# Odd heads store the convolution kernel unsplit and are split into high and low parts on chip; the group store, strip load, splits and waits are rearranged around that

A Trainium2 kernel in raw Bass, reviewed for correctness before it was run.

## The reference

~~~python
import numpy as np
import jax
import jax.numpy as jnp
def _softmax(x, axis=-1):
    return jax.nn.softmax(x, axis=axis)
def _gelu(x):
    return jax.nn.gelu(x, approximate=True)
def _silu(x):
    return jax.nn.silu(x)
def _sigmoid(x):
    return jax.nn.sigmoid(x)
def _layernorm(x, axis=-1, eps=1e-05):
    m = jnp.mean(x, axis=axis, keepdims=True)
    v = jnp.var(x, axis=axis, keepdims=True)
    return (x - m) / jnp.sqrt(v + eps)
def _scatter_add(tgt, idx, src, axis=0):
    return tgt.at[idx].add(src)
def _segment_sum(src, seg, n):
    return jax.ops.segment_sum(src, seg, n)
kernel_name = 'mk_cond_resid_d2_seqx_r8_51c48e'
def setup_inputs(seed: int=0):
    np.random.seed(seed)
    _w = jnp.asarray
    def _rec_inputs():
        import jax
        import jax.numpy as jnp
        _rk = jax.random.key(seed)
        x = -0.0003929 + 0.9999 * jax.random.normal(jax.random.fold_in(_rk, 1), (128, 32, 512), jnp.float32)
        _lenS = 32 - jax.random.randint(jax.random.fold_in(_rk, 7), (128,), 0, max(1, 32 // 4) + 1, jnp.int32)
        _lenS2 = 32 - jax.random.randint(jax.random.fold_in(_rk, 8), (128,), 0, max(1, 32 // 4) + 1, jnp.int32)
        itok_B_78_3631 = jax.random.randint(jax.random.fold_in(_rk, 11), (128,), 78, 454, jnp.int32)
        itok_B_6_15 = jax.random.randint(jax.random.fold_in(_rk, 12), (128,), 6, 16, jnp.int32)
        return (x, itok_B_78_3631, itok_B_6_15)
    x, itok_B_78_3631, itok_B_6_15 = _rec_inputs()
    def _L0_cond_setup():
        import math
        import jax, jax.numpy as jnp
        import numpy as np
        B, H, N, L = (16, 32, 64, 512)
        DT_MIN, DT_MAX = (0.001, 0.1)
        def _get_kernel(log_dt, C, log_A_real, A_imag, length):
            dt = jnp.exp(log_dt)
            Cc = C[..., 0] + 1j * C[..., 1]
            A = -jnp.exp(log_A_real) + 1j * A_imag
            dtA = A * dt[:, None]
            Ct = Cc * (jnp.exp(dtA) - 1.0) / A
            P = dtA[:, :, None] * jnp.arange(length, dtype=jnp.float32)
            K = 2.0 * jnp.einsum('hn,hnl->hl', Ct, jnp.exp(P)).real
            return K
        key = jax.random.key(seed)
        ks = jax.random.split(key, 5)
        u = jax.random.normal(ks[0], (B, H, L), dtype=jnp.float32)
        log_dt = jax.random.uniform(ks[1], (H,), dtype=jnp.float32) * (math.log(DT_MAX) - math.log(DT_MIN)) + math.log(DT_MIN)
        C = jax.random.normal(ks[2], (H, N, 2), dtype=jnp.float32)
        log_A_real = jnp.log(0.5 * jnp.ones((H, N), dtype=jnp.float32))
        A_imag = math.pi * jnp.broadcast_to(jnp.arange(N, dtype=jnp.float32), (H, N))
        D = jax.random.normal(ks[3], (H,), dtype=jnp.float32)
        length = jax.random.randint(ks[4], (B,), 1, L + 1, dtype=jnp.int32)
        return {'u': u, 'log_dt': log_dt, 'C': C, 'log_A_real': log_A_real, 'A_imag': A_imag, 'D': D, 'length': length}
    _L0_cond_all = _L0_cond_setup()
    _L0_cond_in = {k: v for k, v in _L0_cond_all.items() if k in ('log_dt', 'C', 'log_A_real', 'A_imag', 'D')}
    del _L0_cond_all
    def _L1_cond_setup():
        import jax, jax.numpy as jnp
        import numpy as np
        B, S, D_IN, D_OUT = (4, 256, 512, 512)
        RANK, MAX_LORAS = (16, 32)
        key = jax.random.key(seed)
        ks = jax.random.split(key, 6)
        x = jax.random.normal(ks[0], (B, S, D_IN), dtype=jnp.float32)
        adapter_ids = jax.random.randint(ks[1], (B,), 0, MAX_LORAS)
        base_weight = jax.random.normal(ks[2], (D_OUT, D_IN), dtype=jnp.float32) * D_IN ** (-0.5)
        base_bias = jax.random.normal(ks[3], (D_OUT,), dtype=jnp.float32) * 0.01
        lora_A_w = jax.random.normal(ks[4], (MAX_LORAS, RANK, D_IN), dtype=jnp.float32) * D_IN ** (-0.5)
        lora_B_w = jax.random.normal(ks[5], (MAX_LORAS, D_OUT, RANK), dtype=jnp.float32) * RANK ** (-0.5)
        return {'x': x, 'adapter_ids': adapter_ids, 'base_weight': base_weight, 'base_bias': base_bias, 'lora_A_w': lora_A_w, 'lora_B_w': lora_B_w}
    _L1_cond_all = _L1_cond_setup()
    _L1_cond_in = {k: v for k, v in _L1_cond_all.items() if k in ('base_weight', 'base_bias', 'lora_A_w', 'lora_B_w')}
    del _L1_cond_all
    return {'x': x, 'itok_B_78_3631': itok_B_78_3631, 'itok_B_6_15': itok_B_6_15, 'L0_cond_log_dt': _L0_cond_in['log_dt'], 'L0_cond_C': _L0_cond_in['C'], 'L0_cond_log_A_real': _L0_cond_in['log_A_real'], 'L0_cond_A_imag': _L0_cond_in['A_imag'], 'L0_cond_D': _L0_cond_in['D'], 'L1_cond_base_weight': _L1_cond_in['base_weight'], 'L1_cond_base_bias': _L1_cond_in['base_bias'], 'L1_cond_lora_A_w': _L1_cond_in['lora_A_w'], 'L1_cond_lora_B_w': _L1_cond_in['lora_B_w']}
def reference(x, itok_B_78_3631, itok_B_6_15, L0_cond_log_dt, L0_cond_C, L0_cond_log_A_real, L0_cond_A_imag, L0_cond_D, L1_cond_base_weight, L1_cond_base_bias, L1_cond_lora_A_w, L1_cond_lora_B_w):
    import jax
    import jax.numpy as jnp
    def _L0_cond_ref(u, log_dt, C, log_A_real, A_imag, D, length):
        import math
        import jax, jax.numpy as jnp
        import numpy as np
        B, H, N, L = (16, 32, 64, 512)
        DT_MIN, DT_MAX = (0.001, 0.1)
        def _get_kernel(log_dt, C, log_A_real, A_imag, length):
            dt = jnp.exp(log_dt)
            Cc = C[..., 0] + 1j * C[..., 1]
            A = -jnp.exp(log_A_real) + 1j * A_imag
            dtA = A * dt[:, None]
            Ct = Cc * (jnp.exp(dtA) - 1.0) / A
            P = dtA[:, :, None] * jnp.arange(length, dtype=jnp.float32)
            K = 2.0 * jnp.einsum('hn,hnl->hl', Ct, jnp.exp(P)).real
            return K
        Bq, Hq, Lq = u.shape
        K = _get_kernel(log_dt, C, log_A_real, A_imag, Lq)
        n = 2 * Lq
        kf = jnp.fft.rfft(K, n=n)
        uf = jnp.fft.rfft(u, n=n)
        y = jnp.fft.irfft(uf * kf[None], n=n)[..., :Lq]
        y = y + u * D[:, None]
        mask = (jnp.arange(Lq)[None, :] < length[:, None]).astype(u.dtype)
        return y * mask[:, None, :]
    def _L1_cond_ref(x, adapter_ids, base_weight, base_bias, lora_A_w, lora_B_w):
        import jax, jax.numpy as jnp
        import numpy as np
        B, S, D_IN, D_OUT = (4, 256, 512, 512)
        RANK, MAX_LORAS = (16, 32)
        result = jnp.einsum('bsd,od->bso', x, base_weight) + base_bias
        A = lora_A_w[adapter_ids]
        Bw = lora_B_w[adapter_ids]
        h = jnp.einsum('bsd,brd->bsr', x, A)
        lora_out = jnp.einsum('bsr,bor->bso', h, Bw)
        result = result + lora_out
        return result.astype(x.dtype)
    x = x + _L0_cond_ref(x, L0_cond_log_dt, L0_cond_C, L0_cond_log_A_real, L0_cond_A_imag, L0_cond_D, itok_B_78_3631)
    x = x + _L1_cond_ref(x, itok_B_6_15, L1_cond_base_weight, L1_cond_base_bias, L1_cond_lora_A_w, L1_cond_lora_B_w)
    return x
_drawn_inputs = setup_inputs
def setup_inputs(seed=0):
    import zlib
    import numpy as np
    out = dict(_drawn_inputs(seed))
    spreads = {'L0_cond_log_A_real': (-0.6931471824645996, 0.2)}
    factors = {'L1_cond_base_bias': 8.0}
    for name, (base, spread) in spreads.items():
        noise = np.random.default_rng([zlib.crc32(name.encode()), seed]).standard_normal(out[name].shape)
        drawn = base * np.exp(spread * noise) if base else spread * noise
        out[name] = jnp.asarray(drawn.astype(out[name].dtype))
    for name, factor in factors.items():
        out[name] = (out[name] * factor).astype(out[name].dtype)
    return out
~~~

## The kernel before

This version passed the check below.

Parts that the change does not touch are left out, as marked.

~~~python
import math
from contextlib import ExitStack
import concourse.bass as bass
from concourse import mybir
F32 = mybir.dt.float32
F32R = mybir.dt.float32r
I32 = mybir.dt.int32
ALU = mybir.AluOpType
ACT = mybir.ActivationFunctionType
P = 128
NB, NH, L = 128, 32, 512
NS = 64
LC = L // P
AD, R = 32, 16
NA, NC = 16, 32
NL = NA + NC
BT = P // NH
NT = NB // BT
BR = BT * R
PAD = P + L
assert NA * NC == L and 2 * NS == P and 2 * BR == P
INV_2PI = 1 / (2 * math.pi)
TWO_PI_HI = 6.28125
TWO_PI_LO = 2 * math.pi - TWO_PI_HI
TURN = 6.283185
SMALL_TURN = 6.283184
ROUND = 1.5 * 2.0 ** 23
# ... lines 28 to 30 left out
GROUPS = ((0, 4), (4, 8), (8, 16), (16, 24), (24, 32))
G = 8
NG = len(GROUPS)
XS = 4
ZS = 4
KS = 2
XP = 2
XT = 4
TS = 2
BS = XS
OS = XS
AHEAD = 6
EARLY = NH - 2
NW = 4
PRE = 8
X_AT = {3: 8, 5: 9, 7: 10, 9: 11, 11: 12, 13: 13, 15: 14, 17: 15}
A_AT, W_AT = 5, 12
SPLIT_B, SPLIT_A, SPLIT_W = 7, 11, 18
K_AFTER = {2: 0, 3: 7, 4: 14}
STEPS_AT = {3: (4, 5, 6, 7, 8, 9), 4: (11, 12, 13, 14, 15, 16)}
QA = 2
BC = AD * R // NW
assert BC == P and NW == LC == XT and EARLY % XS == TS
def build(nc, x_conv, x_tile, params, table, d_row, length, ids_all, w_t, bias, a_t, b_rows, row_of, out):
    ctx = ExitStack()
    with ctx:
        def sb(name, shape, dt=F32):
            return ctx.enter_context(nc.sbuf_tensor(name, shape, dt))
        def pb(name, shape):
            return ctx.enter_context(nc.psum_tensor(name, shape, F32))
        def sem(name):
            return ctx.enter_context(nc.semaphore(name))
        k_pad = nc.dram_tensor("k_pad", (NH, 2, PAD), F32, kind="Internal").ap()
        b_tab = nc.dram_tensor("b_tab", (2 * AD * R, L), F32, kind="Internal").ap()
# ... lines 65 to 107 left out
        b_idx = sb("b_idx", [P, NT], I32)
        ag = sb("ag", [P, TS, LC, 2, BT, R], F32R)
        own = sb("own", [BR, NH, BT])
        bias_sb = sb("bias_sb", [P, L])
        x_t = sb("x_t", [P, XT, L])
        h_b = sb("h_b", [BR, TS, 2 * P])
        h_s = sb("h_s", [BR, TS, 2 * P])
        h_m = sb("h_m", [BR, TS, P])
        h_hi = sb("h_hi", [P, TS, P], F32R)
        h_lo = sb("h_lo", [P, TS, P], F32R)
        b_hl = strip[:, :, 0, :]
        o_sb = a_raw[:, :, :].rearrange("p a k -> p (a k)").rearrange("p (s l) -> p s l", s=OS)
        k_ps = pb("k_ps", [P, KS, L])
        z_ps = pb("z_ps", [P, ZS, L])
        y_ps = pb("y_ps", [P, TS, L])
        h_ps = z_ps
        par_in, table_in, d_in, len_in, ids_in = (sem(n) for n in ("par_in", "table_in", "d_in", "len_in", "ids_in"))
        w_in, a_in, b_in, bias_in, row_in = (sem(n) for n in ("w_in", "a_in", "b_in", "bias_in", "row_in"))
        x_landed = [sem(f"x_landed{n}") for n in range(NH // XP)]
        strip_landed = [sem(f"strip_landed{s}") for s in range(XS)]
        xt_landed = [sem(f"xt_landed{s}") for s in range(XT)]
        b_landed = [sem(f"b_landed{s}") for s in range(BS)]
        stored = [sem(f"stored{s}") for s in range(OS)]
        tab_hi_stored, tab_lo_stored = sem("tab_hi_stored"), sem("tab_lo_stored")
        k_stored, pad_stored = sem("k_stored"), sem("pad_stored")
        pool_step, dve_step = sem("pool_step"), sem("dve_step")
        pos_ready, zeroed, eye_ready, own_ready = (sem(n) for n in ("pos_ready", "zeroed", "eye_ready", "own_ready"))
        ea_ready, zr_ready, th_ready, den_ready, m_ready, rec_ready = (
            sem(n) for n in ("ea_ready", "zr_ready", "th_ready", "den_ready", "m_ready", "rec_ready"))
        scaled, exponents, mags, angle_ready, cs_ready, phased = (
            sem(n) for n in ("scaled", "exponents", "mags", "angle_ready", "cs_ready", "phased"))
        reduced, sines_ready, factors, k_done, k_hi_done, k_lo_done = (
            sem(n) for n in ("reduced", "sines_ready", "factors", "k_done", "k_hi_done", "k_lo_done"))
        conv_done, z_masked = sem("conv_done"), sem("z_masked")
        x1_done, x1_early, xhi_early, xlo_early = (sem(n) for n in ("x1_done", "x1_early", "xhi_early", "xlo_early"))
        xc_hi_done, xc_lo_done = sem("xc_hi_done"), sem("xc_lo_done")
        w_eye, w_hi_done, w_split = sem("w_eye"), sem("w_hi_done"), sem("w_split")
        a_hi_done, a_split, ids_ready = sem("a_hi_done"), sem("a_split"), sem("ids_ready")
        gathered, act_gathered, idx_ready = (sem(n) for n in ("gathered", "act_gathered", "idx_ready"))
        xhi_done, xlo_done, tab_hi, tab_lo = sem("xhi_done"), sem("xlo_done"), sem("tab_hi"), sem("tab_lo")
        h_done, hb_done, hs_done, h2_done, hm_done, hhi_done, hlo_done = (
            sem(n) for n in ("h_done", "hb_done", "hs_done", "h2_done", "hm_done", "hhi_done", "hlo_done"))
        base_done, y_done, o_done = sem("base_done"), sem("y_done"), sem("o_done")
        def in_chunks(a):
            return a.rearrange("p (c n) -> p c n", c=LC)
        def z_rows(t, h0=0, h1=NH):
            return z_all[:, h0:h1, :, bass.ds(t * BT, BT)].rearrange("p h c b -> p c h b")
        def by_head(a, h0=0, h1=NH):
            return a.rearrange("p c (h b) -> p c h b", b=BT)[:, :, h0:h1, :]
        block = ctx.enter_context(nc.Block())
        @block.sync
        def _(sp):
            def load_x(n):
                sp.dma_start(z_all[:, n * XP:(n + 1) * XP, :, :].rearrange("p h c b -> p h (c b)"),
                             x_conv[:, n * XP:(n + 1) * XP, :]).then_inc(x_landed[n], 16)
            sp.dma_start(par[:, :, :], params).then_inc(par_in, 16)
            sp.dma_start(tab[:, :], table).then_inc(table_in, 16)
            sp.dma_start(d_sb[:, :], d_row).then_inc(d_in, 16)
            load_x(0)
            load_x(1)
            sp.wait_ge(zeroed, 1)
            sp.dma_start(k_pad[:, :, 0:P].rearrange("h e p -> (h e) p"), zero[:, :]).then_inc(pad_stored, 16)
            sp.dma_start(x_t[:, :, :], b_rows).then_inc(b_in, 16)
            sp.dma_start(len_sb[:, :], length.to_broadcast((P, NB))).then_inc(len_in, 16)
            for n in range(2, PRE):
                load_x(n)
            def load_strip(h, s):
                src = bass.AP(tensor=k_pad.tensor, offset=k_pad.offset + 2 * h * PAD + 1,
                              ap=[[1, P], [PAD, 2], [1, L]])
                sp.dma_start(strip[:, s, :, :].bitcast(F32), src).then_inc(strip_landed[s], 16)
            sp.wait_ge(pad_stored, 16)
            for h in range(NH):
                for k, (h0, h1) in enumerate(GROUPS):
                    if h == h0:
                        sp.wait_ge(k_stored, 16 * (k + 1))
                if h >= XS:
                    sp.wait_ge(conv_done, h + 1 - XS)
                load_strip(h, h % XS)
                if h in X_AT:
                    load_x(X_AT[h])
                if h == 3:
                    sp.dma_start(ids[:, :], ids_all).then_inc(ids_in, 16)
                    sp.dma_start(row_c[:, :], row_of).then_inc(row_in, 16)
                if h == A_AT:
                    sp.dma_start(a_raw[:, :, :], a_t).then_inc(a_in, 16)
                if h == W_AT:
                    sp.dma_start(w_sb[:, :, :], w_t).then_inc(w_in, 16)
                    sp.dma_start(bias_sb[:, :], bias.to_broadcast((P, L))).then_inc(bias_in, 16)
                if h == 14:
                    sp.wait_ge(tab_hi, NW)
                    sp.dma_start(b_tab[0:AD * R, :].rearrange("(n p) l -> p n l", p=P),
                                 w_hi[:, :, :].bitcast(F32)).then_inc(tab_hi_stored, 16)
                if h == 16:
                    sp.wait_ge(tab_lo, NW)
                    sp.dma_start(b_tab[AD * R:2 * AD * R, :].rearrange("(n p) l -> p n l", p=P),
                                 w_lo[:, :, :].bitcast(F32)).then_inc(tab_lo_stored, 16)
            def load_x_tile(t, s):
                sp.dma_start(x_t[:, s, :], x_tile[t]).then_inc(xt_landed[s], 16)
            def store(t, s):
                sp.wait_ge(o_done, t + 1)
                rows_of = out.rearrange("(t b h) l -> t h b l", b=BT, h=NH)[bass.ds(t, 1), :, :, :]
                sp.dma_start(rows_of.rearrange("o h b l -> (o h) b l"), o_sb[:, s, :]).then_inc(stored[s], 16)
            def pass_tile(t, s):
                sp.wait_ge(xlo_done, t + (1 - XT))
                load_x_tile(t, s % XT)
                if not isinstance(t, int) or t >= AHEAD:
# ... lines 214 to 216 left out
            for t in range(XT, 2 * OS):
                pass_tile(t, t)
            with sp.Fori(2, NT // OS) as lap:
                for s in range(OS):
                    pass_tile(lap * OS + s, s)
            for t in range(NT - AHEAD, NT):
                store(t, t % OS)
            for s in range(OS):
                sp.wait_ge(stored[s], 16 * (NT // OS))
        @block.gpsimd
        def _(pool):
            steps = [0]
            def link(ins):
                steps[0] += 1
                ins.then_inc(pool_step, 1)
                pool.wait_ge(pool_step, steps[0])
            g = nc.gpsimd
            g.memset(zero[:, :], 0.0).then_inc(zeroed, 1)
            link(g.memset(row0[:, :], 0.0))
            g.memset(row0[:, 0:1], 1.0).then_inc(zeroed, 1)
            link(g.memset(eye[:, :], 0.0))
            g.affine_select(out=eye[:, :], in_=eye[:, :], compare_op=ALU.not_equal, fill=1.0,
                            base=0, pattern=[[-1, P]], channel_multiplier=1).then_inc(eye_ready, 1)
            pool.wait_ge(eye_ready, 1)
            ai = par[:, 1, :]
            def twice(a):
                return a.unsqueeze(1).to_broadcast((P, 2, NH))
            pool.wait_ge(par_in, 16)
            pool.wait_ge(table_in, 16)
            link(g.tensor_scalar(par[:, 3:5, :], par[:, 3:5, :], tab[:, NL:NL + 1], None, ALU.mult))
            link(g.tensor_tensor(sm[:, 1, :], ai, ai, ALU.mult))
            link(g.tensor_tensor(sm[:, 6:8, :], par[:, 4:6, :], twice(ai), ALU.mult))
            pool.wait_ge(ea_ready, 1)
            link(g.tensor_tensor(sm[:, 0, :], ea[:, :], ea[:, :], ALU.mult))
            link(g.tensor_tensor(sm[:, 2, :], sm[:, 0, :], sm[:, 1, :], ALU.add))
            g.tensor_scalar(sm[:, 2, :], sm[:, 2, :], 0.5, None, ALU.mult).then_inc(den_ready, 1)
            pool.wait_ge(den_ready, 1)
            link(g.tensor_tensor(sm[:, 4:6, :], par[:, 2:4, :], twice(ea[:, :]), ALU.mult))
            link(g.tensor_tensor(sm[:, 4, :], sm[:, 4, :], sm[:, 6, :], ALU.subtract))
            g.tensor_tensor(sm[:, 5, :], sm[:, 5, :], sm[:, 7, :], ALU.add).then_inc(m_ready, 1)
            pool.wait_ge(m_ready, 1)
            pool.wait_ge(rec_ready, 1)
            g.tensor_tensor(sm[:, 4:6, :], sm[:, 4:6, :], twice(sm[:, 3, :]), ALU.mult).then_inc(scaled, 1)
            pool.wait_ge(scaled, 1)
            g.iota(pos, pattern=[[P, LC], [0, NB]], base=0, channel_multiplier=1).then_inc(pos_ready, 1)
            link(g.memset(own[:, :, :], 1.0))
            link(g.affine_select(out=own[:, :, :], in_=own[:, :, :], compare_op=ALU.is_ge, fill=0.0, base=0,
                                 pattern=[[0, NH], [-R, BT]], channel_multiplier=1))
            g.affine_select(out=own[:, :, :], in_=own[:, :, :], compare_op=ALU.is_ge, fill=0.0, base=R - 1,
                            pattern=[[0, NH], [R, BT]], channel_multiplier=-1).then_inc(own_ready, 1)
            pool.wait_ge(own_ready, 1)
            link(g.memset(h_lo[BR:P, :, :].bitcast(F32), 0.0))
            for n in range(NW):
                pool.wait_ge(tab_hi, n + 1)
                g.tensor_tensor(w_lo[:, n, :], x_t[:, n, :], w_hi[:, n, :].bitcast(F32),
                                ALU.subtract).then_inc(tab_lo, 1)
            for n in range(NW):
                part = slice(n * AD // NW, (n + 1) * AD // NW)
                pool.wait_ge(a_hi_done, n + 1)
                g.tensor_tensor(a_hl[:, part, 1, :], a_raw[:, part, :], a_hl[:, part, 0, :].bitcast(F32),
                                ALU.subtract).then_inc(a_split, 1)
            pool.wait_ge(w_in, 16)
            for c in range(LC):
                d = w_sb[:, c, c * P:(c + 1) * P]
                g.tensor_tensor(d, d, eye[:, :], ALU.add).then_inc(w_eye, 1)
            pool.wait_ge(w_eye, LC)
            pool.wait_ge(tab_lo_stored, 16)
            for n in range(LC):
                pool.wait_ge(w_hi_done, n + 1)
                g.tensor_tensor(w_lo[:, n, :], w_sb[:, n, :], w_hi[:, n, :].bitcast(F32),
                                ALU.subtract).then_inc(w_split, 1)
            def gather(t, s):
                for q in range(QA, BT):
                    i = pool.value_load(ids[0:1, t * BT + q:t * BT + q + 1], min_val=0, max_val=AD - 1)
                    src = a_hl[:, bass.ds(i, 1), :, :].bitcast(F32).rearrange("p o e (c r) -> p (o e) c r", c=LC)
                    last = g.tensor_copy(ag[:, s, :, :, q, :].rearrange("p c e r -> p e c r"), src)
                last.then_inc(gathered, 1)
            def gather_b(t):
                g.indirect_dma_start(out=b_hl[:, t % BS, :].bitcast(F32), out_offset=None, in_=b_tab,
                                     in_offset=bass.IndirectOffsetOnAxis(ap=b_idx[:, t:t + 1], axis=0)
                                     ).then_inc(b_landed[t % BS], 16)
            pool.wait_ge(tab_hi_stored, 16)
            pool.wait_ge(idx_ready, 1)
            pool.wait_ge(ids_ready, 1)
            pool.wait_ge(a_split, NW)
            pool.wait_ge(w_split, NW)
            for t in range(NT):
                if t >= TS:
                    pool.wait_ge(h_done, t + (1 - TS))
                gather(t, t % TS)
                if t < BS:
                    pool.wait_ge(conv_done, NH - BS + t + 1)
                else:
                    pool.wait_ge(y_done, t + (1 - BS))
                gather_b(t)
        @block.scalar
        def _(act):
            def split_x(h):
                act.wait_ge(x_landed[h // XP], 16)
                if h >= XS:
                    act.wait_ge(conv_done, h + 1 - XS)
                act.activation(xp[:, h % XS, :, 0, :], z_all[:, h, :, :], ACT.Copy).then_inc(xc_hi_done, 1)
            def magnitudes(n, h0, h1):
                act.wait_ge(exponents, n)
                act.activation(mag[:, h0:h1, :], mag[:, h0:h1, :], ACT.Exp).then_inc(mags, 1)
            def group_sines(k):
                n = GROUPS[k][1] - GROUPS[k][0]
                act.wait_ge(reduced, k + 1)
                act.activation(sines[:, 0:n, :], xx[:, 0:n, :], ACT.Sin, scale=TURN).then_inc(sines_ready, 1)
            def group_store(k):
                (h0, h1), s = GROUPS[k], k % KS
                n = h1 - h0
                act.wait_ge(k_done, k + 1)
                if k >= KS:
                    act.wait_ge(k_stored, 16 * (k + 1 - KS))
                act.activation(k_sb[:, s, 0:n, 0, :], k_ps[0:NA, s, 0:n * NC].rearrange("a (h c) -> a h c", c=NC),
                               ACT.Copy).then_inc(k_hi_done, 1)
                act.wait_ge(k_hi_done, k + 1)
                act.wait_ge(k_lo_done, k + 1)
                if k >= 1:
                    act.wait_ge(k_stored, 16 * k)
                act.dma_start(k_pad[h0:h1, :, P:PAD].rearrange("h e (a c) -> a (h e) c", a=NA),
                              k_sb[:, s, 0:n, :, :].bitcast(F32).rearrange("a h e c -> a (h e) c")
                              ).then_inc(k_stored, 16)
            act.wait_ge(par_in, 16)
            act.activation(ea[:, :], par[:, 0, :], ACT.Exp).then_inc(ea_ready, 1)
            split_x(0)
            split_x(1)
            act.wait_ge(zr_ready, 1)
            act.activation(th[:, :], zr[:, :], ACT.Tanh, scale=0.5).then_inc(th_ready, 1)
            magnitudes(1, 0, GROUPS[1][1])
            act.wait_ge(angle_ready, 1)
            act.activation(cs[:, :, :], cs_x[:, :, :], ACT.Sin, scale=SMALL_TURN).then_inc(cs_ready, 1)
            group_sines(0)
            split_x(2)
            split_x(3)
            group_store(0)
            group_sines(1)
            magnitudes(2, GROUPS[1][1], NH)
            group_store(1)
            group_sines(2)
            for h in range(XS, NH):
                for k, last in K_AFTER.items():
                    if h == last + XS:
                        group_store(k)
                split_x(h)
                for k, at in STEPS_AT.items():
                    if h == at[3]:
                        group_sines(k)
                if SPLIT_B <= h < SPLIT_B + NW:
                    n = h - SPLIT_B
                    act.wait_ge(b_in, 16)
                    act.activation(w_hi[:, n, :], x_t[:, n, :], ACT.Copy).then_inc(tab_hi, 1)
                if SPLIT_A <= h < SPLIT_A + NW:
                    n = h - SPLIT_A
                    part = slice(n * AD // NW, (n + 1) * AD // NW)
                    act.wait_ge(a_in, 16)
                    act.activation(a_hl[:, part, 0, :], a_raw[:, part, :], ACT.Copy).then_inc(a_hi_done, 1)
                if SPLIT_W <= h < SPLIT_W + LC:
                    n = h - SPLIT_W
                    act.wait_ge(w_eye, LC)
                    act.wait_ge(tab_hi_stored, 16)
                    act.activation(w_hi[:, n, :], w_sb[:, n, :], ACT.Copy).then_inc(w_hi_done, 1)
            def gather(t, s):
                for q in range(QA):
                    i = act.value_load(ids[0:1, bass.ds(t * BT + q, 1)], min_val=0, max_val=AD - 1)
                    src = a_hl[:, bass.ds(i, 1), :, :].bitcast(F32).rearrange("p o e (c r) -> p (o e) c r", c=LC)
                    for e in range(2):
                        last = act.activation(ag[:, s, :, e, q, :], src[:, e, :, :], ACT.Copy)
                last.then_inc(act_gathered, 1)
            def x1_hi(t, s, first):
                act.wait_ge(x1_done, t + 1)
                if not first:
                    act.wait_ge(base_done, t + (1 - XS))
                act.activation(xp[:, s % XS, :, 0, :], in_chunks(x_t[:, s % XT, :]), ACT.Copy).then_inc(xhi_done, 1)
            def h_down(t, b):
                act.wait_ge(h_done, t + 1)
                act.activation(h_b[:, b, :], h_ps[BR:P, b, 0:2 * P], ACT.Copy).then_inc(hb_done, 1)
            def h_rounded(t, b, first):
                act.wait_ge(hm_done, t + 1)
                if not first:
                    act.wait_ge(y_done, t + (1 - TS))
                for o in (0, BR):
                    act.activation(h_hi[o:o + BR, b, :], h_m[:, b, :], ACT.Copy).then_inc(hhi_done, 1)
            def step(i, s):
                known, b = isinstance(i, int), (s + 1) % TS
                if not known or i + 3 < NT:
                    x1_hi(i + 3, s + 3, known and i + 3 < XS)
                h_down(i + 1, b)
                if not known or i + 3 < NT:
                    gather(i + 3, b)
                h_rounded(i + 1, b, known and i + 1 < TS)
            act.wait_ge(ids_ready, 1)
            act.wait_ge(a_split, NW)
            act.wait_ge(x1_early, 1)
            act.activation(by_head(xp[:, 0, :, 0, :], 0, EARLY), by_head(in_chunks(x_t[:, 0, :]), 0, EARLY),
                           ACT.Copy).then_inc(xhi_early, 1)
            gather(0, 0)
            act.wait_ge(x1_done, 1)
            act.activation(by_head(xp[:, 0, :, 0, :], EARLY, NH), by_head(in_chunks(x_t[:, 0, :]), EARLY, NH),
                           ACT.Copy).then_inc(xhi_done, 1)
            gather(1, 1)
            h_down(0, 0)
# ... lines 420 to 431 left out
        def _(dve):
# ... lines 433 to 437 left out
            V = nc.vector
# ... lines 439 to 462 left out
            def small_angles():
                k, a = an[:, 0, :], an[:, 1, :]
                link(V.tensor_scalar(k, zi[:, :], INV_2PI, ROUND, ALU.mult, ALU.add))
                link(V.tensor_scalar(k, k, -ROUND, None, ALU.add))
                link(V.scalar_tensor_tensor(a, k, -TWO_PI_HI, zi[:, :], ALU.mult, ALU.add))
                link(V.scalar_tensor_tensor(a, k, -TWO_PI_LO, a, ALU.mult, ALU.add))
                link(V.tensor_scalar(cs_x[:, 1, :], a, INV_2PI, None, ALU.mult))
                link(V.tensor_scalar(k, cs_x[:, 1, :], -0.25, None, ALU.is_lt))
                V.scalar_tensor_tensor(cs_x[:, 0, :], k, -0.25, cs_x[:, 1, :], ALU.add, ALU.add).then_inc(angle_ready, 1)
            turn = cs_x[:, 1, :]
            def coefficients():
                dve.wait_ge(th_ready, 1)
                link(V.tensor_scalar(ez[:, 0, :], th[:, :], -1.0, 1.0, ALU.mult, ALU.add))
                link(V.reciprocal(ez[:, 1, :], ez[:, 0, :]))
                link(V.scalar_tensor_tensor(ez[:, 2, :], th[:, :], 1.0, ez[:, 1, :], ALU.add, ALU.mult))
                dve.wait_ge(cs_ready, 1)
                dve.wait_ge(scaled, 1)
                link(V.tensor_tensor(cs[:, :, :], cs[:, :, :], ez[:, 2, :].unsqueeze(1).to_broadcast((P, 2, NH)), ALU.mult))
                link(V.tensor_scalar(cs[:, 0, :], cs[:, 0, :], 1.0, None, ALU.add))
                link(V.tensor_tensor(cs_m[:, 0:2, :], cs[:, :, :], sm[:, 4, :].unsqueeze(1).to_broadcast((P, 2, NH)),
                                     ALU.mult))
                link(V.tensor_tensor(cs_m[:, 2:4, :], cs[:, :, :], sm[:, 5, :].unsqueeze(1).to_broadcast((P, 2, NH)),
                                     ALU.mult))
                link(V.tensor_tensor(ct[:, 0, :], cs_m[:, 0, :], cs_m[:, 3, :], ALU.add))
                link(V.tensor_tensor(ct[:, 1, :], cs_m[:, 2, :], cs_m[:, 1, :], ALU.subtract))
            def k_low(k):
                n, s = GROUPS[k][1] - GROUPS[k][0], k % KS
                dve.wait_ge(k_hi_done, k + 1)
                V.tensor_tensor(k_sb[:, s, 0:n, 1, :], k_ps[0:NA, s, 0:n * NC].rearrange("a (h c) -> a h c", c=NC),
                                k_sb[:, s, 0:n, 0, :].bitcast(F32), ALU.subtract).then_inc(k_lo_done, 1)
            def group(k):
                (h0, h1), s = GROUPS[k], k % KS
                n = h1 - h0
                u, v, x = uu[:, 0:n, :], vv[:, 0:n, :], xx[:, 0:n, :]
                lag = tab[:, 0:NL].unsqueeze(1).to_broadcast((P, n, NL))
                def wide(a, m):
                    return a[:, h0:h1].unsqueeze(2).to_broadcast((P, n, m))
                def turns():
                    link(V.tensor_tensor(u[:, :, NA:NA + NL], wide(turn, NL), lag, ALU.mult))
                def phases():
                    c = u[:, :, 2 * NA:NA + NL]
                    V.tensor_scalar(u[:, :, 0:NA], u[:, :, NA:2 * NA], -0.25, None, ALU.add).then_inc(phased, 1)
                    V.tensor_scalar(c, c, tab[:, NL + 1:NL + 2], None, ALU.add).then_inc(phased, 1)
                    dve.wait_ge(phased, 2 * (k + 1))
                def whole():
                    link(V.tensor_scalar(v, u, ROUND, -ROUND, ALU.add, ALU.add))
                def fraction():
                    if k:
                        dve.wait_ge(sines_ready, k)
                    V.tensor_tensor(x, u, v, ALU.subtract).then_inc(reduced, 1)
                def multiply():
                    dve.wait_ge(sines_ready, k + 1)
                    if k >= KS:
                        dve.wait_ge(k_done, k + 1 - KS)
                    link(V.tensor_tensor(gg[:, s, 0:n, :], sines[:, 0:n, 0:NA], wide(ct[:, 0, :], NA), ALU.mult))
                    link(V.tensor_tensor(g2[:, 0:n, :], sines[:, 0:n, NA:2 * NA], wide(ct[:, 1, :], NA), ALU.mult))
                    link(V.tensor_tensor(gg[:, s, 0:n, :], gg[:, s, 0:n, :], g2[:, 0:n, :], ALU.add))
                def scale():
                    dve.wait_ge(mags, 1 if k < 2 else 2)
                    V.tensor_tensor(gg[:, s, 0:n, :], gg[:, s, 0:n, :], mag[:, h0:h1, 0:NA], ALU.mult).then_inc(factors, 1)
                    V.tensor_tensor(ee[:, s, 0:n, :], sines[:, 0:n, 2 * NA:NA + NL], mag[:, h0:h1, NA:NL],
                                    ALU.mult).then_inc(factors, 1)
                return [turns, phases, whole, fraction, multiply, scale]
            def adapter_ids():
                dve.wait_ge(ids_in, 16)
# ... lines 528 to 534 left out
                V.tensor_scalar(b_idx[:, :], ids[:, NB:NB + NT], float(R), row_c[:, :], ALU.mult,
                                ALU.add).then_inc(idx_ready, 1)
            def masks():
                dve.wait_ge(pos_ready, 1)
# ... lines 539 to 541 left out
            def remainder(h):
                dve.wait_ge(xc_hi_done, h + 1)
                V.tensor_tensor(xp[:, h % XS, :, 1, :], z_all[:, h, :, :], xp[:, h % XS, :, 0, :].bitcast(F32),
                                ALU.subtract).then_inc(xc_lo_done, 1)
            def head(h, b0=0, b1=NB):
                dve.wait_ge(conv_done, h + 1)
# ... lines 548 to 594 left out
            def x1_of(t, s, lap):
                dve.wait_ge(xt_landed[s % XT], 16 * (lap + 1))
                xt = by_head(in_chunks(x_t[:, s % XT, :]))
                V.tensor_tensor(xt, xt, z_rows(t), ALU.add).then_inc(x1_done, 1)
            def x1_remainder(t, s):
                dve.wait_ge(xhi_done, t + 1)
                V.tensor_tensor(xp[:, s % XS, :, 1, :], in_chunks(x_t[:, s % XT, :]),
                                xp[:, s % XS, :, 0, :].bitcast(F32), ALU.subtract).then_inc(xlo_done, 1)
            def h_masked(t, b):
                dve.wait_ge(hb_done, t + 1)
                V.tensor_tensor(h_s[:, b, :], h_ps[0:BR, b, 0:2 * P], h_b[:, b, :], ALU.add).then_inc(hs_done, 1)
                dve.wait_ge(hs_done, t + 1)
                V.tensor_tensor(h_s[:, b, 0:P], h_s[:, b, 0:P], h_s[:, b, P:2 * P], ALU.add).then_inc(h2_done, 1)
                dve.wait_ge(h2_done, t + 1)
                V.tensor_tensor(h_m[:, b, :], h_s[:, b, 0:P], own[:, :, :].rearrange("p h b -> p (h b)"),
                                ALU.mult).then_inc(hm_done, 1)
            def h_remainder(t, b):
                dve.wait_ge(hhi_done, 2 * t + 2)
                V.tensor_tensor(h_lo[0:BR, b, :], h_m[:, b, :], h_hi[0:BR, b, :].bitcast(F32),
                                ALU.subtract).then_inc(hlo_done, 1)
            def step(i, s, lap):
                known = isinstance(i, int)
                def there(t):
                    return not known or 0 <= t < NT
                if there(i - 1):
# ... lines 620 to 622 left out
                    V.tensor_tensor(o_sb[:, (s - 1) % OS, :], y_ps[:, (s - 1) % TS, :], bias_sb[:, :],
                                    ALU.add).then_inc(o_done, 1)
                if there(i + 4):
                    x1_of(i + 4, s + 4, lap + (s + 4) // XT)
# ... lines 627 to 632 left out
            def part_of_x1(h0, h1, done):
                xt = by_head(in_chunks(x_t[:, 0, :]), h0, h1)
                V.tensor_tensor(xt, xt, z_rows(0, h0, h1), ALU.add).then_inc(done, 1)
            def part_of_remainder(h0, h1, done):
                V.tensor_tensor(by_head(xp[:, 0, :, 1, :], h0, h1), by_head(in_chunks(x_t[:, 0, :]), h0, h1),
                                by_head(xp[:, 0, :, 0, :].bitcast(F32), h0, h1), ALU.subtract).then_inc(done, 1)
            for h in range(NH - XS, EARLY):
                head(h)
# ... lines 641 to 667 left out
            for i in range(NT - 2 * OS + 1, NT + 1):
                step(i, i % OS, i // OS)
        @block.tensor
        def _(pe):
            def keep_warm(n):
                for _ in range(n):
                    nc.tensor.matmul(y_ps[:, 0, :], xp[:, 0, 0, 0, :], xp[:, 0, :, 0, :], start=True, stop=True)
            def group(k):
                (h0, h1), s = GROUPS[k], k % KS
                pe.wait_ge(factors, 2 * (k + 1))
                if k >= KS:
                    pe.wait_ge(k_lo_done, k + 1 - KS)
                for i in range(h1 - h0):
                    nc.tensor.matmul(k_ps[0:NA, s, i * NC:(i + 1) * NC], gg[:, s, i, :], ee[:, s, i, :],
                                     start=(i == 0), stop=False)
                nc.tensor.matmul(k_ps[0:NA, s, 0:(h1 - h0) * NC:NC], row0[:, :], d_sb[:, h0:h1],
                                 start=False, stop=True).then_inc(k_done, 1)
            def head(h):
                pe.wait_ge(strip_landed[h % XS], 16 * (h // XS + 1))
                pe.wait_ge(xc_lo_done, h + 1)
                if h >= ZS:
                    pe.wait_ge(z_masked, h + 1 - ZS)
                terms = [(m, t, e) for m in range(LC) for t, e in ((0, 0), (0, 1), (1, 0))]
                for n, (m, t, e) in enumerate(terms):
                    last = nc.tensor.matmul(z_ps[:, h % ZS, m * P:L], strip[:, h % XS, t, m * P:(m + 1) * P],
                                            xp[:, h % XS, 0:LC - m, e, :], start=(n == 0), stop=(n == len(terms) - 1))
                last.then_inc(conv_done, 1)
            pe.wait_ge(d_in, 16)
            pe.wait_ge(zeroed, 2)
            group(0)
            pe.wait_ge(xc_hi_done, 1)
            keep_warm(6)
            group(1)
# ... lines 701 to 706 left out
            def tile_h(t, s, first):
                pe.wait_ge(gathered, t + 1)
                pe.wait_ge(act_gathered, t + 1)
                pe.wait_ge(xlo_done, t + 1)
                if not first:
                    pe.wait_ge(hs_done, t + (1 - TS))
                for c in range(LC):
                    last = nc.tensor.matmul(h_ps[:, s % TS, 0:2 * P],
                                            ag[:, s % TS, c, :, :, :].rearrange("p e b r -> p (e b r)"),
                                            xp[:, s % XS, c, :, :].rearrange("p e n -> p (e n)"),
                                            start=(c == 0), stop=(c == LC - 1))
                last.then_inc(h_done, 1)
            def tile_base(t, s, first):
                if not first:
                    pe.wait_ge(o_done, t + (1 - TS))
                terms = [(c, e, w) for c in range(LC) for e, w in ((0, w_hi), (0, w_lo), (1, w_hi))]
                for n, (c, e, w) in enumerate(terms):
# ... lines 724 to 726 left out
            def tile_b(t, s, lap):
                b = s % TS
                pe.wait_ge(b_landed[s % BS], 16 * (lap + 1))
                pe.wait_ge(hlo_done, t + 1)
                nc.tensor.matmul(y_ps[:, b, :], h_hi[:, b, :], b_hl[:, s % BS, :], start=False, stop=False)
                nc.tensor.matmul(y_ps[:, b, :], h_lo[:, b, :], b_hl[:, s % BS, :],
                                 start=False, stop=True).then_inc(y_done, 1)
            pe.wait_ge(z_masked, EARLY)
            pe.wait_ge(w_split, NW)
            pe.wait_ge(xlo_early, 1)
            tile_h(0, 0, True)
            for t in range(TS):
# ... lines 739 to 756 left out
def kernel(**inputs):
# ... lines 758 to 790 left out
    args = [nc.dram_tensor(k, a.shape, mybir.dt.from_np(a.dtype), kind="ExternalInput").ap()
            for k, a in arrays.items()]
    args.append(nc.dram_tensor("out", (NB * NH, L), F32, kind="ExternalOutput").ap())
# ... lines 794 to 797 left out
~~~

## The change

The version reduces the traffic of the Toeplitz strips. Even heads still read a rounded high part and a remainder from `k_pad`. Odd heads store the fp32 kernel once, load one strip of it into `strip[:, s, 1, :]`, have the scalar engine round it into `strip[:, s, 0, :]`, and have GpSimd subtract in place to leave the remainder. GpSimd's table, adapter and weight splits are woven between the strip splits so that neither engine waits out of order.

~~~diff
--- before.py
+++ after.py
@@ -137,8 +137,10 @@
         scaled, exponents, mags, angle_ready, cs_ready, phased = (
             sem(n) for n in ("scaled", "exponents", "mags", "angle_ready", "cs_ready", "phased"))
         reduced, sines_ready, factors, k_done, k_hi_done, k_lo_done = (
             sem(n) for n in ("reduced", "sines_ready", "factors", "k_done", "k_hi_done", "k_lo_done"))
+        k_cleared, k_raw_done, s_hi_done, strip_split = (
+            sem(n) for n in ("k_cleared", "k_raw_done", "s_hi_done", "strip_split"))
         conv_done, z_masked = sem("conv_done"), sem("z_masked")
         x1_done, x1_early, xhi_early, xlo_early = (sem(n) for n in ("x1_done", "x1_early", "xhi_early", "xlo_early"))
         xc_hi_done, xc_lo_done = sem("xc_hi_done"), sem("xc_lo_done")
         w_eye, w_hi_done, w_split = sem("w_eye"), sem("w_hi_done"), sem("w_split")
@@ -171,8 +173,12 @@
             sp.dma_start(len_sb[:, :], length.to_broadcast((P, NB))).then_inc(len_in, 16)
             for n in range(2, PRE):
                 load_x(n)
             def load_strip(h, s):
+                if h % 2:
+                    src = bass.AP(tensor=k_pad.tensor, offset=k_pad.offset + 2 * h * PAD + 1, ap=[[1, P], [1, L]])
+                    sp.dma_start(strip[:, s, 1, :].bitcast(F32), src).then_inc(strip_landed[s], 16)
+                    return
                 src = bass.AP(tensor=k_pad.tensor, offset=k_pad.offset + 2 * h * PAD + 1,
                               ap=[[1, P], [PAD, 2], [1, L]])
                 sp.dma_start(strip[:, s, :, :].bitcast(F32), src).then_inc(strip_landed[s], 16)
             sp.wait_ge(pad_stored, 16)
@@ -231,8 +237,9 @@
                 ins.then_inc(pool_step, 1)
                 pool.wait_ge(pool_step, steps[0])
             g = nc.gpsimd
             g.memset(zero[:, :], 0.0).then_inc(zeroed, 1)
+            g.memset(k_sb[:, :, :, :, :].bitcast(F32), 0.0).then_inc(k_cleared, 1)
             link(g.memset(row0[:, :], 0.0))
             g.memset(row0[:, 0:1], 1.0).then_inc(zeroed, 1)
             link(g.memset(eye[:, :], 0.0))
             g.affine_select(out=eye[:, :], in_=eye[:, :], compare_op=ALU.not_equal, fill=1.0,
@@ -265,27 +272,38 @@
             g.affine_select(out=own[:, :, :], in_=own[:, :, :], compare_op=ALU.is_ge, fill=0.0, base=R - 1,
                             pattern=[[0, NH], [R, BT]], channel_multiplier=-1).then_inc(own_ready, 1)
             pool.wait_ge(own_ready, 1)
             link(g.memset(h_lo[BR:P, :, :].bitcast(F32), 0.0))
-            for n in range(NW):
-                pool.wait_ge(tab_hi, n + 1)
-                g.tensor_tensor(w_lo[:, n, :], x_t[:, n, :], w_hi[:, n, :].bitcast(F32),
-                                ALU.subtract).then_inc(tab_lo, 1)
-            for n in range(NW):
-                part = slice(n * AD // NW, (n + 1) * AD // NW)
-                pool.wait_ge(a_hi_done, n + 1)
-                g.tensor_tensor(a_hl[:, part, 1, :], a_raw[:, part, :], a_hl[:, part, 0, :].bitcast(F32),
-                                ALU.subtract).then_inc(a_split, 1)
-            pool.wait_ge(w_in, 16)
-            for c in range(LC):
-                d = w_sb[:, c, c * P:(c + 1) * P]
-                g.tensor_tensor(d, d, eye[:, :], ALU.add).then_inc(w_eye, 1)
-            pool.wait_ge(w_eye, LC)
-            pool.wait_ge(tab_lo_stored, 16)
-            for n in range(LC):
-                pool.wait_ge(w_hi_done, n + 1)
-                g.tensor_tensor(w_lo[:, n, :], w_sb[:, n, :], w_hi[:, n, :].bitcast(F32),
-                                ALU.subtract).then_inc(w_split, 1)
+            for h in range(1, NH):
+                at = h + 2
+                if h % 2:
+                    pool.wait_ge(s_hi_done, (h + 1) // 2)
+                    raw = strip[:, h % XS, 1, :]
+                    g.tensor_tensor(raw, raw.bitcast(F32), strip[:, h % XS, 0, :].bitcast(F32),
+                                    ALU.subtract).then_inc(strip_split, 1)
+                if SPLIT_B <= at < SPLIT_B + NW:
+                    n = at - SPLIT_B
+                    pool.wait_ge(tab_hi, n + 1)
+                    g.tensor_tensor(w_lo[:, n, :], x_t[:, n, :], w_hi[:, n, :].bitcast(F32),
+                                    ALU.subtract).then_inc(tab_lo, 1)
+                if SPLIT_A <= at < SPLIT_A + NW:
+                    n = at - SPLIT_A
+                    part = slice(n * AD // NW, (n + 1) * AD // NW)
+                    pool.wait_ge(a_hi_done, n + 1)
+                    g.tensor_tensor(a_hl[:, part, 1, :], a_raw[:, part, :], a_hl[:, part, 0, :].bitcast(F32),
+                                    ALU.subtract).then_inc(a_split, 1)
+                if at == SPLIT_W - 1:
+                    pool.wait_ge(w_in, 16)
+                    for c in range(LC):
+                        d = w_sb[:, c, c * P:(c + 1) * P]
+                        g.tensor_tensor(d, d, eye[:, :], ALU.add).then_inc(w_eye, 1)
+                    pool.wait_ge(w_eye, LC)
+                    pool.wait_ge(tab_lo_stored, 16)
+                if SPLIT_W <= at < SPLIT_W + LC:
+                    n = at - SPLIT_W
+                    pool.wait_ge(w_hi_done, n + 1)
+                    g.tensor_tensor(w_lo[:, n, :], w_sb[:, n, :], w_hi[:, n, :].bitcast(F32),
+                                    ALU.subtract).then_inc(w_split, 1)
             def gather(t, s):
                 for q in range(QA, BT):
                     i = pool.value_load(ids[0:1, t * BT + q:t * BT + q + 1], min_val=0, max_val=AD - 1)
                     src = a_hl[:, bass.ds(i, 1), :, :].bitcast(F32).rearrange("p o e (c r) -> p (o e) c r", c=LC)
@@ -310,8 +328,12 @@
                     pool.wait_ge(y_done, t + (1 - BS))
                 gather_b(t)
         @block.scalar
         def _(act):
+            def split_strip(h):
+                act.wait_ge(strip_landed[h % XS], 16 * (h // XS + 1))
+                act.activation(strip[:, h % XS, 0, :], strip[:, h % XS, 1, :].bitcast(F32),
+                               ACT.Copy).then_inc(s_hi_done, 1)
             def split_x(h):
                 act.wait_ge(x_landed[h // XP], 16)
                 if h >= XS:
                     act.wait_ge(conv_done, h + 1 - XS)
@@ -328,11 +350,14 @@
                 n = h1 - h0
                 act.wait_ge(k_done, k + 1)
                 if k >= KS:
                     act.wait_ge(k_stored, 16 * (k + 1 - KS))
-                act.activation(k_sb[:, s, 0:n, 0, :], k_ps[0:NA, s, 0:n * NC].rearrange("a (h c) -> a h c", c=NC),
-                               ACT.Copy).then_inc(k_hi_done, 1)
+                pairs_of = k_ps[0:NA, s, 0:n * NC].rearrange("a (h o c) -> a h o c", o=2, c=NC)
+                k_out = k_sb[:, s, 0:n, 0, :].rearrange("a (h o) c -> a h o c", o=2)
+                act.activation(k_out[:, :, 0, :], pairs_of[:, :, 0, :], ACT.Copy).then_inc(k_hi_done, 1)
+                act.activation(k_out[:, :, 1, :].bitcast(F32), pairs_of[:, :, 1, :], ACT.Copy).then_inc(k_raw_done, 1)
                 act.wait_ge(k_hi_done, k + 1)
+                act.wait_ge(k_raw_done, k + 1)
                 act.wait_ge(k_lo_done, k + 1)
                 if k >= 1:
                     act.wait_ge(k_stored, 16 * k)
                 act.dma_start(k_pad[h0:h1, :, P:PAD].rearrange("h e (a c) -> a (h e) c", a=NA),
@@ -349,17 +374,21 @@
             act.activation(cs[:, :, :], cs_x[:, :, :], ACT.Sin, scale=SMALL_TURN).then_inc(cs_ready, 1)
             group_sines(0)
             split_x(2)
             split_x(3)
+            act.wait_ge(k_cleared, 1)
             group_store(0)
             group_sines(1)
             magnitudes(2, GROUPS[1][1], NH)
             group_store(1)
             group_sines(2)
+            split_strip(1)
             for h in range(XS, NH):
                 for k, last in K_AFTER.items():
                     if h == last + XS:
                         group_store(k)
+                if h % 2:
+                    split_strip(h - 2)
                 split_x(h)
                 for k, at in STEPS_AT.items():
                     if h == at[3]:
                         group_sines(k)
@@ -376,8 +405,9 @@
                     n = h - SPLIT_W
                     act.wait_ge(w_eye, LC)
                     act.wait_ge(tab_hi_stored, 16)
                     act.activation(w_hi[:, n, :], w_sb[:, n, :], ACT.Copy).then_inc(w_hi_done, 1)
+            split_strip(NH - 1)
             def gather(t, s):
                 for q in range(QA):
                     i = act.value_load(ids[0:1, bass.ds(t * BT + q, 1)], min_val=0, max_val=AD - 1)
                     src = a_hl[:, bass.ds(i, 1), :, :].bitcast(F32).rearrange("p o e (c r) -> p (o e) c r", c=LC)
@@ -487,10 +517,12 @@
                 link(V.tensor_tensor(ct[:, 1, :], cs_m[:, 2, :], cs_m[:, 1, :], ALU.subtract))
             def k_low(k):
                 n, s = GROUPS[k][1] - GROUPS[k][0], k % KS
                 dve.wait_ge(k_hi_done, k + 1)
-                V.tensor_tensor(k_sb[:, s, 0:n, 1, :], k_ps[0:NA, s, 0:n * NC].rearrange("a (h c) -> a h c", c=NC),
-                                k_sb[:, s, 0:n, 0, :].bitcast(F32), ALU.subtract).then_inc(k_lo_done, 1)
+                k_out = k_sb[:, s, 0:n, :, :].rearrange("a (h o) e c -> a h o e c", o=2)
+                V.tensor_tensor(k_out[:, :, 0, 1, :],
+                                k_ps[0:NA, s, 0:n * NC].rearrange("a (h o c) -> a h o c", o=2, c=NC)[:, :, 0, :],
+                                k_out[:, :, 0, 0, :].bitcast(F32), ALU.subtract).then_inc(k_lo_done, 1)
             def group(k):
                 (h0, h1), s = GROUPS[k], k % KS
                 n = h1 - h0
                 u, v, x = uu[:, 0:n, :], vv[:, 0:n, :], xx[:, 0:n, :]
@@ -682,9 +714,12 @@
                                      start=(i == 0), stop=False)
                 nc.tensor.matmul(k_ps[0:NA, s, 0:(h1 - h0) * NC:NC], row0[:, :], d_sb[:, h0:h1],
                                  start=False, stop=True).then_inc(k_done, 1)
             def head(h):
-                pe.wait_ge(strip_landed[h % XS], 16 * (h // XS + 1))
+                if h % 2:
+                    pe.wait_ge(strip_split, (h + 1) // 2)
+                else:
+                    pe.wait_ge(strip_landed[h % XS], 16 * (h // XS + 1))
                 pe.wait_ge(xc_lo_done, h + 1)
                 if h >= ZS:
                     pe.wait_ge(z_masked, h + 1 - ZS)
                 terms = [(m, t, e) for m in range(LC) for t, e in ((0, 0), (0, 1), (1, 0))]
~~~

## The check

The check is the build for the chip, then a run in the instruction-level simulator with its race detector on. The run must end, and the outputs must be finite and agree with the reference within bounds. The ways it can end:

A. it passes
B. a data race: two accesses to the same memory (SBUF, PSUM or DRAM) that nothing orders, a PSUM bank conflict among them
C. a semaphore race: a wait that different increments can meet, or an increment or clear that is not ordered with a wait and can change what the wait sees
D. deadlock or hang: instructions wait on each other for ever, whether the build finds the cycle, the simulator stops, or the run times out
E. NaN or inf turns up in an output or on the way
F. wrong values: finite, but they differ from the reference by more than the check allows
G. a read of memory that was never written or still holds another tile's data, or an access out of bounds
H. the build refuses the kernel: no space, an operand or instruction that the hardware rules do not allow, or a check of the builder such as low-precision accumulation
I. the chip stops the program with an error

## The review, before the run

**Group store and PSUM (least trusted).** `group_store` now reads one bank of `k_ps` twice on the scalar engine.
- The even-head activation increments `k_hi_done`. The odd-head activation follows at once and increments `k_raw_done`.
- `k_low` on the vector engine waits only for `dve.wait_ge(k_hi_done, k + 1)`, then reads `k_ps[0:NA, s, ...]`.
- Each `k_ps` slot is 512 fp32, exactly one 2 KiB bank, and both readers use partitions 0–15, which is one quadrant.
- Nothing orders the odd-head read against `k_low`. `act.wait_ge(k_lo_done, k + 1)` comes after both activations, and the vector engine never waits for `k_raw_done`.

In the old version the single scalar read finished before `k_hi_done`, so the two engines took turns. The columns now differ (odd against even heads), so no byte is shared. However, the Trainium skill's PSUM page says two engines on one bank and quadrant collide even when both only read, at disjoint columns too. All five groups have this pair. The remaining doubt is whether the race detector counts two reads as a bank conflict.

**Reuse of `k_ps` by the PE.** `group(k)` waits for `k_lo_done`, which no longer covers the odd-head read. Another chain does.
- `factors` needs `sines_ready` k+1.
- The scalar engine issues `group_sines(2)` after `group_store(0)`, which waited for `k_raw_done`.
- `group_sines(3)` at h=7 follows `group_store(1)`, and `group_sines(4)` at h=14 follows `group_store(2)` at h=4. Safe.

**`k_sb`.** GpSimd clears it, and `act.wait_ge(k_cleared, 1)` precedes the first write. `k_low` inherits that order through `k_hi_done`. Every group starts at an even head, so the parity of the slot index is the parity of the head, and odd e=1 entries stay zero. The store waits for hi, raw and low. Reuse of a slot waits for `k_stored`. The scalar and vector writes interleave but share no byte, much as `ag` is already filled by two engines.

**Strips.** Odd heads always use slots 1 and 3. The source offset `2 * h * PAD + 1` selects e=0, where the raw kernel was stored. The chain is DMA, `strip_landed`, scalar hi, `s_hi_done`, GpSimd low, `strip_split`, PE. The next load into the slot waits for `conv_done`. Both halves are covered transitively, as is the later `b_hl` gather into e=0.

**Counts.** `split_strip` runs for 1, then 3 to 29 at h=5 to 31, then 31, which gives 16 increments. GpSimd and PE wait for `(h + 1) // 2`, from 1 to 16. `strip_landed` still gains 16 per head. The four new semaphores bring the visible total to about 105.

**Deadlock.** GpSimd iteration h matches scalar iteration h+2, and both do the strip first and the table work second.
- h=5: strip 5 before `tab_hi` 1. The scalar engine gives `s_hi_done` 3 and then `tab_hi` 1 in iteration 7.
- h=15: strip 15 precedes the wait for `tab_lo_stored`. SP issues that store at its h=16 after conv 12, which needs only earlier strips.
- h=16: the wait for `w_hi_done` 1 needs scalar h=18. That needs conv 14 and group 4's store, so strip 13 is enough.
- `split_strip(1)` sits after `group_sines(2)`. Group 2's factors appear not to depend on conv 1, judging by `K_AFTER`; the vector and PE loops are partly hidden.

**Numerics and build.** Raw minus rounded high is the same subtraction as before, with F32R outputs. The views bitcast between equal widths. The engine views in the splits have at most two free dimensions. The `k_sb` memset names four, but they are contiguous.

Chances: A 0.36, B 0.53, C 0.02, D 0.03, E 0.01, F 0.01, G 0.01, H 0.02, I 0.01.

Forecast: B

## The result

The version failed with a data race.

~~~text
PsumBankConflict: PSUM bank conflict (core 0): DVE READ(k_ps) and the earlier Activation READ(k_ps) both use PSUM bank 0, partitions 0-31, and nothing orders them: the earlier instruction is Activation instruction #11 and engine DVE is only synchronized with Activation instructions through #10. Two engines may not access one 2048-byte PSUM bank within the same 32-partition quadrant at the same time, reads included and whether or not their bytes overlap (here partitions 0-15 on Activation and 0-15 on DVE): the bank is one single-ported RAM per partition and the hardware does not arbitrate. On trn2 the NEFF runs to completion and NRT reports TRAINIUM_NC_ERROR_TYPE_PSUM_COLLISION (NRT_EXEC_COMPLETED_WITH_ERR, code 1004), a colliding read can return corrupted data and a colliding Activation or DVE write is mostly dropped; measured for every pairing of a PE write, an Activation read or write and a DVE read or write in one block, clean across quadrants and across banks. Order the two with a semaphore wait, or put them on different banks. (neuron-cc's scheduler fences such pairs, in a pass concourse does not run; Tile serializes the accesses to each PSUM bank.)
Prior Instruction I-1576 : ACT Activation out=[dt.float32@k_sb_set+64:[[1024, 16], [128, 2], [1, 32]]] in=[dt.float32@k_ps_set+32:[[1024, 16], [64, 2], [1, 32]], 0, 1, 0] func=ActivationFunctionType.Copy  update:S[k_raw_done]++1
Current Instruction I-2600 : DVE TensorTensor wait:S[k_hi_done]>=1 out=[dt.float32r@k_sb_set+32:[[1024, 16], [128, 2], [1, 32]]] in=[dt.float32@k_ps_set:[[1024, 16], [64, 2], [1, 32]], dt.float32@k_sb_set:[[1024, 16], [128, 2], [1, 32]]] op=AluOpType.subtract  update:S[k_lo_done]++1
~~~

## The repair

A later version passed the same check. Against the failing version:

~~~diff
--- before.py
+++ after.py
@@ -512,18 +512,19 @@
                 link(V.tensor_tensor(cs_m[:, 0:2, :], cs[:, :, :], sm[:, 4, :].unsqueeze(1).to_broadcast((P, 2, NH)),
                                      ALU.mult))
                 link(V.tensor_tensor(cs_m[:, 2:4, :], cs[:, :, :], sm[:, 5, :].unsqueeze(1).to_broadcast((P, 2, NH)),
                                      ALU.mult))
                 link(V.tensor_tensor(ct[:, 0, :], cs_m[:, 0, :], cs_m[:, 3, :], ALU.add))
                 link(V.tensor_tensor(ct[:, 1, :], cs_m[:, 2, :], cs_m[:, 1, :], ALU.subtract))
             def k_low(k):
                 n, s = GROUPS[k][1] - GROUPS[k][0], k % KS
                 dve.wait_ge(k_hi_done, k + 1)
+                dve.wait_ge(k_raw_done, k + 1)
                 k_out = k_sb[:, s, 0:n, :, :].rearrange("a (h o) e c -> a h o e c", o=2)
                 V.tensor_tensor(k_out[:, :, 0, 1, :],
                                 k_ps[0:NA, s, 0:n * NC].rearrange("a (h o c) -> a h o c", o=2, c=NC)[:, :, 0, :],
                                 k_out[:, :, 0, 0, :].bitcast(F32), ALU.subtract).then_inc(k_lo_done, 1)
             def group(k):
                 (h0, h1), s = GROUPS[k], k % KS
                 n = h1 - h0
                 u, v, x = uu[:, 0:n, :], vv[:, 0:n, :], xx[:, 0:n, :]
                 lag = tab[:, 0:NL].unsqueeze(1).to_broadcast((P, n, NL))
~~~

## Why

The change splits the scalar engine's evacuation of a group from PSUM into two activations. The first reads the even heads of `k_ps` and ends with `.then_inc(k_hi_done, 1)`. The second reads the odd heads of the same slot and ends with `.then_inc(k_raw_done, 1)`. No wait stands between them.

On the vector engine, `k_low` still waits only for `dve.wait_ge(k_hi_done, k + 1)`. It then reads the even heads of `k_ps` as the first input of its subtract. Once the first activation completes, that wait is met, and the second activation and the subtract may both read the slot.

One `k_ps` slot is 512 fp32 values, a whole 2 KiB bank. Both reads cover partitions 0–15, which lie in one quadrant. Their columns differ: the tool prints the activation's input at `k_ps_set+32` and the subtract's at `k_ps_set`. A bank conflict does not need shared bytes.

The message fits group 0. The subtract waits for `S[k_hi_done]>=1`, and the `[64, 2]` dimension is the two head pairs of a group of four. Nine activations precede `group_store(0)` in code order: `ea`, two `split_x`, `th`, `magnitudes(1, ...)`, `cs`, `group_sines(0)` and two more `split_x`. The even-head read is then the tenth and the odd-head read the eleventh. That agrees with "Activation instruction #11" and "only synchronized with Activation instructions through #10".

The wait in `group_store` on `k_lo_done` cannot help, because it comes after both activations. `act.wait_ge(k_raw_done, k + 1)` orders only the scalar engine and its store, not the vector engine. In the earlier version one activation read all heads before `k_hi_done`, so that one wait separated the two readers.

The repair is one line in `k_low`: `dve.wait_ge(k_raw_done, k + 1)`. The odd-head activation raises `k_raw_done` once per group when it completes, so the subtract now starts after both scalar reads of the group. This is a real cure. The line adds no cycle, since the odd-head activation follows the even-head one, which `k_low` already waits for, with no wait between them. As a side effect, `k_lo_done` again stands for the end of every read of the slot, which is what `group` on the PE waits for before reuse.

The price is that the subtract waits for one more activation; no timing is shown. The strip load, the strip splits, the woven GpSimd loop and the `k_cleared` memset are unchanged in the repaired version, which passed, so none of them caused the failure.

The message names one pair only. All five groups run the same code and had the same gap, but no run above reports the other four.

## On a chip

It would probably do harm. The Trainium skill's PSUM page measures a scalar read against a vector read of one bank and quadrant, disjoint columns included, as raising `PSUM_COLLISION` (status 1004) and mostly returning wrong data when the two overlap in time. This kernel was not run on a chip, so the actual overlap of these two reads is not shown.

## The review in hindsight

The review was right and named the exact pair. The deciding step was to compare the semaphores on each side: `k_low` "waits only for `dve.wait_ge(k_hi_done, k + 1)`", while the odd-head read signals `k_raw_done`, for which "the vector engine never waits". It then worked out that both reads fall in one bank and one quadrant, so the disjoint columns gave no protection.

Its one weakness is the 0.36 left on a pass, on the doubt "whether the race detector counts two reads as a bank conflict". The PSUM page it cited treats reads against reads as a collision, and the letter for a data race named a PSUM bank conflict outright, so more weight on B was justified.

Its argument that the PE's reuse of `k_ps` was safe through `sines_ready` was not contradicted by the run.

## What to carry to other kernels

When one PSUM read is split into two instructions, look at every wait that used to mean "the other engine is done with this bank" and see whether it now fires after only the first half. Judge PSUM ordering by bank and 32-partition quadrant, with reads counted against reads; disjoint columns do not separate two engines. Check that every other engine that touches the bank next is ordered after the instruction a new completion semaphore announces, by waiting for it or through another wait that implies it, as the PE here is through `k_lo_done`; a wait in the consumer of the data alone does not give that order.
